# A change to a kernel

A Trainium2 kernel in raw Bass. Each change is traced through the code before it is run; then its result is given, and at the end why.

## The inputs

From the reference program:

~~~python
kernel_name = 'mk_gnn_resnorm_d4_gnn_r8_f2c5f4'
~~~

The reference program's inputs, by name, type and shape:

~~~text
x: float32 [12500, 64]
src: int32 [200000]
dst: int32 [200000]
edge_attr_64: float32 [200000, 64]
edge_type_8: int32 [200000]
edge_weight: float32 [200000]
L0_gnn_W_self: float32 [64, 64]
L0_gnn_W_neigh: float32 [64, 64]
L0_gnn_bias: float32 [64]
L1_gnn_W1: float32 [64, 64]
L1_gnn_b1: float32 [64]
L1_gnn_W2: float32 [64, 64]
L1_gnn_b2: float32 [64]
L2_gnn_W: float32 [64, 128]
L2_gnn_b: float32 [64]
L2_gnn_gamma: float32 [64]
L2_gnn_beta: float32 [64]
L3_gnn_W_self: float32 [64, 64]
L3_gnn_b_self: float32 [64]
L3_gnn_W: float32 [8, 64, 64]
L3_gnn_att_src: float32 [8, 64]
L3_gnn_att_dst: float32 [8, 64]
L3_gnn_bias: float32 [8, 64]
~~~

## The kernel

This version passes the check below. Parts that the changes do not touch are left out, as marked.

~~~python
import concourse.bass as bass
from concourse import mybir
from contextlib import ExitStack
N, E, D, R = 12500, 200000, 64, 8
P, S = 128, 8
GE = P * S
G = -(-E // GE)
EP = G * GE
Q = 4
IT = G // Q
W = 128
NW = -(-N // W)
NP = NW * W
FW = 32
BT = 7
NB = NW // BT
BC = BT * W
# ... lines 18 to 20 left out
HROW = 72
T = EP // P
SG = G // 2
CH = 14
NCH = G // CH
CR = CH * R
H = 64
L = GE + 2 * H
LB = L + 8
LAG = 2 * CH + 4
BODY = 2 * CH
# ... lines 32 to 42 left out
def program(nc, x, src_p, dst_p, type_p, weight_p, dst_f, type_f, dst_c, dst_w, type_w, edge_attr, weights, out):
# ... lines 44 to 46 left out
    x1_d, x2_d, x3_d = dram("x1_d", (NP, D)), dram("x2_d", (NP, D)), dram("x3_d", (NP, D))
    rel_d = dram("rel_d", (NP * R, HROW))
    he_d = dram("he_d", (G, P, S * HROW))
# ... lines 50 to 52 left out
    with ExitStack() as ctx:
        sb = lambda n, s, d=f32: ctx.enter_context(nc.sbuf_tensor(n, s, d))
        ps = lambda n, s: ctx.enter_context(nc.psum_tensor(n, s, f32))
        sem = lambda n: ctx.enter_context(nc.semaphore(n))
        ident, iota = sb("ident", [128, 128]), sb("iota", [128, W])
        fine_col, node_col = sb("fine_col", [128, NP // FW]), sb("node_col", [128, NW])
        half_col = sb("half_col", [128, 2 * NW])
        rel_col = sb("rel_col", [128, R])
# ... lines 61 to 64 left out
        sdw, brow = sb("sdw", [2 * D, 2 * R]), sb("brow", [1, HROW])
        ident_b = sb("ident_b", [HROW + 1, HROW])
        eps_col, root_table = sb("eps_col", [128, 1]), sb("root_table", [128, NS_ROOTS])
        idx = sb("idx", [P, Q, S], i32)
        gat = sb("gat", [P, Q, S, HROW])
        ea = sb("ea", [P, Q, S, D])
        msg = sb("msg", [P, 2, S, HROW])
        oh = sb("oh", [P, 2, S, W])
        dstf, edge_w, typef = [sb(n, [P, G + 1, S]) for n in ("dstf", "edge_w", "typef")]
        trip, trip_s = sb("trip", [128, T * 3]), sb("trip_s", [128, T * 3])
        drow, oht = sb("drow", [128, 2, GE], i16), sb("oht", [128, S * W], bf16)
        toh, sel, sel2 = sb("toh", [P, 2, S, R]), sb("sel", [P, S, 2, 3 * R]), sb("sel2", [P, S, 2])
        own_rel, own_group = sb("own_rel", [CR, 1]), sb("own_group", [CR, CH])
        rec = sb("rec", [P, S * CH])
        sum_t = sb("sum_t", [128, NP + W - FW])
# ... lines 80 to 87 left out
        xs, xt = sb("xs", [128, 2, BT, D]), sb("xt", [128, 2, BC])
        work = sb("work", [128, 4 * LB])
        def part_of(buf, at, *shape):
# ... lines 91 to 93 left out
            flat, names = buf[:, at:at + size], "abc"[:len(shape)]
# ... lines 95 to 101 left out
        tight = lambda buf, n: buf[:, :, :, :].rearrange("p q s c -> p (q s c)")[:, 0:n * S * D]\
            .rearrange("p (q s d) -> p q s d", q=n, s=S)
        got, msg_d = tight(gat, Q), tight(msg, 2)
        pair_of = lambda buf, k, s: buf[:, k, s:s + 2, :].rearrange("p s d -> p (s d)")
# ... lines 106 to 113 left out
        self_h = [part_of(buf, 0, BT, R, D) for buf in (trip, trip_s)]
        self_y = [part_of(buf, BT * R * D, BT, D) for buf in (trip, trip_s)]
        hst = sum_t[:, 0:2 * BT * R * HROW].rearrange("p (u t r c) -> p u t r c", u=2, t=BT, r=R)
# ... lines 117 to 120 left out
        hre = ea[:, :, :, :].rearrange("p q s d -> p (q s d)")[:, 0:2 * S * HROW]
        hre = hre.rearrange("p (u s c) -> p u s c", u=2, s=S)
        spread_of = lambda buf, at, n: buf[0:P, at:at + n * (CH + 2) * R].rearrange("p (s g r) -> p s g r", s=n, r=R)
        wide_most = spread_of(xs[:, :, :, :].rearrange("p u t d -> p (u t d)"), 0, S - 1)
        wide_last = spread_of(trip, 4328, 1)
        wide = [wide_most[:, s, :, :] for s in range(S - 1)] + [wide_last[:, 0, :, :]]
# ... lines 127 to 132 stand in the diff
        any_mask, any_val = [sum_t[:, k * HE:(k + R) * HE].rearrange("p (r e) -> p r e", r=R) for k in (8, 16)]
        any_dst = drow[:, 0, 0:HE]
        any_max, any_self = dtab[:, :, 0:R], dtab[:, :, R:2 * R]
        any_den = part_of(trip_s, 0, NW, R)
        any_col = trip_s[:, NW * R:(NW + 1) * R].unsqueeze(1)
        any_row = ea[0:1, 0, :, :].rearrange("a s d -> a (s d)")[:, 0:HE]
        p_all = ps("p_all", [128, 4, 512])
        p_sum, p_tr = p_all[:, 0:2, :], p_all[:, 2:4, :]
        p_a, p_b = ps("p_a", [128, 2, 512]), ps("p_b", [128, 2, 512])
        p_tr_flat = p_tr[:, :, :].rearrange("p a c -> p (a c)")
        cont = p_all[0:CR, 1:4, :].rearrange("p a c -> p (a c)")[:, 0:LB]
        numbers = p_b[0:P, 1, 512 - W:512]
        turn_bank = {4: [p_tr[:, 0, :], p_tr[:, 1, :]], 5: [p_a[:, 0, :], p_b[:, 1, :]]}
        h_bank = {4: [p_a[:, 0, :], p_a[:, 1, :], p_b[:, 0, :], p_b[:, 1, :]],
                  5: [p_sum[:, 0, :], p_sum[:, 1, :], p_tr[:, 0, :], p_tr[:, 1, :]]}
        sd_bank = [p_sum[:, k, 0:(BT + 1 - k) // 2 * 2 * R].rearrange("p (t c) -> p t c", c=2 * R) for k in range(2)]
        y_bank = [p_a[:, 1, 0:4 * HROW].rearrange("p (t c) -> p t c", c=HROW),
                  p_b[:, 0, 0:3 * HROW].rearrange("p (t c) -> p t c", c=HROW)]
# ... lines 151 to 154 left out
        s_key, s_keyst, s_zero = sem("s_key"), sem("s_keyst"), sem("s_zero")
# ... lines 156 to 167 left out
        s_drused, s_shifted = sem("s_drused"), sem("s_shifted")
        s_near, s_scores, s_laid, s_evict = sem("s_near"), sem("s_scores"), sem("s_laid"), sem("s_evict")
        s_leaky = sem("s_leaky")
        s_gap, s_exp, s_parts, s_back = sem("s_gap"), sem("s_exp"), sem("s_parts"), sem("s_back")
        s_alpha, s_alphad, s_falls = sem("s_alpha"), sem("s_alphad"), sem("s_falls")
# ... lines 173 to 185 left out
        s_sqrt_in, s_sqrt = sem("s_sqrt_in"), sem("s_sqrt")
        roots_upto = {0: 0, 1: 2 * NB, 3: 3 * NB, 5: 4 * NB}
        s_y = {n: sem(f"s_y{n}") for n in (0, 1, 3, 4, 5)}
        s_yst = [sem(f"s_yst{u}") for u in range(2)]
        s_yfree = {n: sem(f"s_yfree{n}") for n in (0, 1, 3, 4, 5)}
        s_table = sem("s_table")
        s_bn, s_bnr = sem("s_bn"), sem("s_bnr")
        s_h, s_hc = [[sem(f"{n}{k}") for k in range(4)] for n in ("s_h", "s_hc")]
        s_sd, s_block, s_redo, s_go = sem("s_sd"), sem("s_block"), sem("s_redo"), sem("s_go")
        s_more = sem("s_more")
        s_vch, s_pch = sem("s_vch"), sem("s_pch")
        s_turn = sem("s_turn")
        every_pass = [*s_idx, *s_gat, *s_free, *s_ea, *s_hest, *s_held, s_pre, s_msg, *s_oh[0], *s_oh[1], *s_oh[2],
                      *s_oh[3], *s_oh[5], *s_agg, *s_sum.values(), s_scan_copy, *s_drow, s_drused, s_shifted,
                      s_near, s_scores, s_laid, s_evict, s_leaky, s_gap, s_exp, s_parts, s_back, s_alpha, s_more, s_zero,
                      *s_xs, *s_xfree, *s_tr.values(), *s_stage.values(), *s_mid.values(), *s_act.values(), *s_mm,
                      s_sqrt_in, s_sqrt, *s_y.values(), *s_yst, *s_yfree.values(), s_table, s_bn, s_bnr,
                      *s_h, *s_hc, s_sd, s_block]
        block = ctx.enter_context(nc.Block())
        class Chain:
            def __init__(self, eng, s):
                self.eng, self.s, self.n = eng, s, 0
            def start(self):
                self.eng.sem_clear(self.s)
# ... lines 210 to 221 left out
        def wait_for(eng, s, v):
            if isinstance(v, int):
                eng.wait_ge(s, v)
            else:
                wait_reg(eng, s, v)
        def behind_the_gather(eng, step):
# ... lines 228 to 233 left out
            for t in range(G - BODY, G + LAG):
                step(t // BODY, t % BODY, t)
        def behind_the_pass(eng, step, more=0):
# ... lines 237 to 241 left out
            for i in range(CH + SETTLE + more):
                step(G // BODY - 2, 2 * BODY + i)
        def block_of(it, c):
            if c < CH + SETTLE:
                return None, None, None
            k, j = (c - CH - SETTLE) // CH, (c - CH - SETTLE) % CH
# ... lines 248 to 252 left out
        def chunk_of(it, i):
            return it * 2 + (i // CH - 1), i % CH
        def group_windows(eng, table, g):
            v = eng.value_load(win[0:1, table, bass.ds(g, 1)], min_val=0, max_val=(NW * G << 16) - 1)
            return eng.snap((v >> 7) & 511), eng.snap((v & 127) + 1), eng.snap(v >> 16)
        def within(v, most):
            return nc.s_assert_within(v, 0, most, skip_runtime_bounds_check_because=(
                "a group's last window holds its largest dst, which is below NP"))
# ... lines 261 to 263 left out
        def two_step(eng, first, second):
            def snap(v):
                return v if isinstance(v, int) else eng.snap(v)
            first(0, 0, 0)
            with eng.Fori(0, NI - 1) as it:
                first(it, 1, snap(it * 2 + 1))
                second(it, 0, snap(it * 2))
                first(snap(it + 1), 0, snap(it * 2 + 2))
                second(it, 1, snap(it * 2 + 1))
            first(NI - 1, 1, NB - 1)
# ... lines 274 to 277 left out
        def turned_tile(u, t):
            return xt[half(t), u, (t // 2) * W:(t // 2 + 1) * W]
# ... lines 280 to 283 left out
        def rows(table, b):
            return table[bass.ds(b * BC, BC), :].rearrange("(t p) d -> p t d", p=W)
        def of_group(buf, g):
            return buf[:, bass.ds(g, 1), :].rearrange("p a s -> p (a s)")
        def bc(ap, *shape):
            return ap.to_broadcast(list(shape))
        def by_tile(ap, width):
            return bc(ap.unsqueeze(2), P, S, width)
# ... lines 292 to 298 left out
        def _(sp):
# ... lines 300 to 302 left out
            sp.dma_start(edge_w[:, 0:G, :].rearrange(flat), weight_p.rearrange(flat)).then_inc(s_load[2], 16)
# ... lines 304 to 317 left out
            sp.dma_start(ident_b[HROW:HROW + 1, :], brow[0:1, :]).then_inc(s_patch, 16)
# ... lines 319 to 332 left out
            def dense_io(n):
# ... lines 334 to 352 left out
                def give(u, it, b, last=False):
                    if n == 2:
                        return
                    wait = wait_reg if not isinstance(b, int) else (lambda e, s, v: e.wait_ge(s, v))
# ... lines 357 to 397 left out
            def pass_io(n):
                def io(it, c):
# ... lines 400 to 418 left out
                    if n < 2 and j == 13:
                        wait_for(sp, s_yst[u], it * 16 + 16 * ((d - CH - SETTLE) // CH // 2 + 1 + NI * stored[n]))
# ... lines 421 to 441 left out
            def near(k):
                sp.dma_start(near_dst_i[:, 0:L], dst_w[bass.ds(k * CR, CR), :]).then_inc(s_near, 16)
                sp.dma_start(near_type_i[:, 0:L], type_w[bass.ds(k * CR, CR), :]).then_inc(s_near, 16)
# ... lines 445 to 447 left out
            sp.wait_ge(s_zero, 3)
            for u in range(2):
                dst_row(u, u)
            def feed(it, i, lo):
                t = it * BODY + i
                a, lo_a = t - LAG, lo - LAG
                if 0 <= lo_a + 1 < G:
                    if lo_a >= 1:
                        wait_for(sp, s_msg, a + 2 * G)
                    if lo_a + 1 >= G - Q:
                        sp.wait_ge(s_free[(lo_a + 1) % Q], 4 * IT + 1)
                    reload((i + 1) % 2, a + 1)
                if lo + 2 < G:
                    wait_for(sp, s_drused, t + 1)
# ... lines 462 to 467 left out
                if j == 2 and CH <= lo < G + CH:
                    if lo >= 2 * CH:
                        wait_for(sp, s_back, k)
                    near(k)
            behind_the_gather(sp, feed)
            with sp.If(out_of_order(sp)):
# ... lines 474 to 478 left out
                sp.dma_start(edge_w[:, 0:G, :].rearrange(flat), weight_p.rearrange(flat)).then_inc(s_any_dma, 16)
# ... lines 480 to 500 left out
                sp.wait_ge(s_zero, 3)
                for u in range(2):
                    dst_row(u, u)
                with sp.Fori(0, IT - 1) as it:
                    for q in range(Q):
                        wait_reg(sp, s_drused, it * Q + (q + 1))
                        dst_row(q % 2, it * Q + (q + 2))
                        refill(3, q, it, key_d)
                for q in range(Q - 2):
                    sp.wait_ge(s_drused, G - Q + q + 1)
# ... lines 511 to 516 left out
                for k in range(3):
                    with sp.Fori(0, G) as g:
                        for h in range(2):
# ... lines 520 to 531 left out
                            if k == 2:
                                sp.dma_start(alpha_d[bass.ds(e, HE)].unsqueeze(0), any_row).then_inc(s_any_dma, 16)
                                sp.wait_ge(s_any_dma, 80)
                sp.dma_start(edge_w[:, 0:G, :], alpha_d.rearrange("(g p s) -> p g s", g=G, p=P)).then_inc(s_alphad, 16)
# ... lines 536 to 546 left out
        def _(pool):
# ... lines 548 to 552 left out
            nc.gpsimd.iota(iota[:, :], pattern=[[1, W]], base=0, channel_multiplier=0, **exact).then_inc(s_const, 1)
# ... lines 554 to 559 left out
            nc.gpsimd.iota(rel_col[:, :], pattern=[[1, R]], base=0, channel_multiplier=0, **exact).then_inc(s_const, 1)
# ... lines 561 to 597 left out
        def _(act):
# ... lines 599 to 606 left out
            nc.scalar.activation(sum_t[0:D + 2, :], bc(blank[0:D + 2, :], D + 2, NP + W - FW), ACT.Copy).then_inc(s_again_exp, 1)
            def stage_in(n, width):
                def copies(it, u, b):
# ... lines 610 to 614 left out
                    nc.scalar.activation(xt[0:D, u, :], p_tr_flat[0:D, 0:BC], ACT.Copy).then_inc(s_stage[n], 1)
# ... lines 616 to 646 left out
            def hidden_rows(u, b):
                wait_for(act, s_mid[1], b + 1)
                for h, bank in ((0, p_a), (1, p_b)):
                    ins = nc.scalar.activation(xt[0:D, u, h * HB:(h + 1) * HB], bank[0:D, 0, 0:HB], ACT.Relu,
# ... lines 651 to 666 left out
            def turn2(u, b):
                wait_for(act, s_mm[2], b + 1)
                wait_for(act, s_tr[2], b + 3)
                nc.scalar.activation(stage[0:D + 1, u, :], p_tr_flat[0:D + 1, 0:BC], ACT.Copy)\
# ... lines 671 to 677 left out
            def layers34():
# ... lines 679 to 686 left out
                act.wait_ge(s_zero, 1)
# ... lines 688 to 690 left out
                def even_tiles(it, u, b):
                    wait_reg(act, s_yfree[4], b + 1)
                    for t in range(0, BT, 2):
                        k, count = h_slot(4, t, b)
                        wait_reg(act, s_h[k], count)
                        nc.scalar.activation(hst[:, u, t, :, 0:D], h_bank[4][k].rearrange("p (r d) -> p r d", r=R), ACT.Copy)\
# ... lines 697 to 700 left out
                act.wait_ge(s_zero, 2)
# ... lines 702 to 704 left out
                act.wait_ge(s_zero, 3)
# ... lines 706 to 710 left out
            def landed(it, i):
                q, t = i % Q, it * BODY + i
                wait_for(act, s_gat[q], it * (128 * BODY // Q) + 128 * (i // Q + 1 + 3 * IT))
                act.dma_start(he_d[bass.ds(t, 1), :, :].rearrange("a p e -> (a p) e"),
                              gat[:, q, :, :].rearrange("p s c -> p (s c)")).then_inc(s_hest[q], 16)
                nc.scalar.activation(score[0:P, bass.ds(t + 1, 1), 0, :].rearrange("p a s -> p (a s)"),
                                     gat[:, q, :, D], ACT.Copy).then_inc(s_scan_copy, 1)
# ... lines 718 to 727 stand in the diff
                ins.then_inc(s_msg, 1)
            to_chunk = lambda buf, at, n: buf[:, at:at + n].rearrange("q (p s) -> q p s", s=S)
            of_turned = lambda bank: bank.rearrange("q (s p) -> q p s", s=S)
            def evict_scores(k):
                wait_for(act, s_laid, k * 2 + 1)
                nc.scalar.activation(to_chunk(edge_s, H, GE), of_turned(p_tr_flat[0:CR, :]), ACT.Copy)
                nc.scalar.activation(to_chunk(edge_s, 0, H), of_turned(p_a[0:CR, 0, 0:H]), ACT.Copy)
                nc.scalar.activation(to_chunk(edge_s, H + GE, H), of_turned(p_a[0:CR, 0, H:2 * H]), ACT.Copy)\
                    .then_inc(s_evict, 1)
            def exponents(k):
                wait_for(act, s_gap, k * 2 + 1)
                nc.scalar.activation(edge_s[:, 0:L], edge_s[:, 0:L], ACT.Exp, scale=-1.0).then_inc(s_exp, 1)
                wait_for(act, s_gap, k * 2 + 2)
                nc.scalar.activation(self_s[:, H:H + GE], self_s[:, H:H + GE], ACT.Exp, scale=-1.0).then_inc(s_exp, 1)
            def store_and_weigh(it, i, lo):
                if LAG <= lo:
                    weigh(it, i, lo - LAG)
                if lo < G:
                    landed(it, i)
                if 1 <= lo <= G:
                    free_slot(*((it, i - 1) if i else (it - 1, BODY - 1)))
                k, j = chunk_of(it, i)
                if CH <= lo < G + CH:
# ... lines 751 to 754 left out
            with act.If(out_of_order(act)):
# ... lines 756 to 759 left out
                with act.Fori(0, IT) as it:
                    for q in range(Q):
                        wait_reg(act, s_pre, it * Q + (q + 1))
                        nc.scalar.activation(msg[:, q % 2, :, 0:D], ea[:, q, :, :], ACT.Relu).then_inc(s_msg, 1)
                        wait_reg(act, s_msg, it * Q + (G + q + 1))
                        act.sem_inc(s_free[q], 1)
                def hidden(it, u, b):
                    wait_reg(act, s_mid[1], b + 1)
                    for h, bank in ((0, p_a), (1, p_b)):
                        ins = nc.scalar.activation(xt[0:D, u, h * HB:(h + 1) * HB], bank[0:D, u, 0:HB], ACT.Relu,
# ... lines 770 to 772 left out
                with act.Fori(0, NI) as it:
                    for u in range(2):
                        b = act.snap(it * 2 + u)
                        wait_reg(act, s_mm[2], b + 1)
                        wait_reg(act, s_tr[2], b + 3)
                        nc.scalar.activation(stage[0:D + 1, u, :], p_tr_flat[0:D + 1, 0:BC], ACT.Copy)\
                            .then_inc(s_stage[2], 1)
                layers34()
                with act.Fori(0, IT) as it:
                    for q in range(Q):
                        t = act.snap(it * Q + q)
# ... lines 784 to 786 left out
                        nc.scalar.activation(score[0:P, bass.ds(t + 1, 1), 0, :].rearrange("p a s -> p (a s)"),
                                             gat[:, q, :, D], ACT.Copy).then_inc(s_scan_copy, 1)
# ... lines 789 to 792 left out
                nc.scalar.activation(any_den, any_self, ACT.Exp).then_inc(s_exp, 1)
                for k in range(2):
                    with act.Fori(0, G) as g:
                        _, cnt, cum = group_windows(act, 1, g)
                        for h in range(2):
                            with act.Fori(0, cnt) as i:
                                wait_reg(act, s_any_gap[k], cum * 2 + cnt * h + i + 1)
                                nc.scalar.activation(any_val, any_val, ACT.Exp).then_inc(s_any_exp[k], 1)
            act.wait_ge(s_sum[5], 1)
            turned_in, root = stage_in(5, HROW), roots(5, 1)
# ... lines 803 to 813 left out
        def _(pe):
            pe.wait_ge(s_const, 2)
            pe.wait_ge(s_cols, 1)
            for c in range(6):
                for a in range(2):
                    at, bank = (c % 2) * G + a * SG, p_b[0:1, 0, :] if c > 3 else p_a[0:1, c // 2, :]
# ... lines 820 to 832 left out
            def sum_pass(n, width, ready, lhs):
                with pe.Fori(0, IT) as it:
                    for q in range(Q):
                        _, cnt, cum = group_windows(pe, 0, it * Q + q)
                        ready(it, q)
                        with pe.Fori(0, cnt) as k:
                            for s in range(S):
                                if s % (S // 2) == 0:
                                    pe.wait_ge(s_oh[n][s // (S // 2)], cum + k + 1)
# ... lines 842 to 912 left out
            def add_up_pairs(n, it, c, rows_of):
# ... lines 914 to 918 left out
                for s in range(0, S, 2):
                    if s % (S // 2) == 0:
                        wait_for(pe, s_oh[n][s // (S // 2)], t + 1)
                    ins = nc.tensor.matmul(p_sum[:, c % 2, 0:2 * W], rows_of(s),
# ... lines 923 to 925 left out
            def turn_block(n, it, c, u, b):
                wait_for(pe, s_xs[u], it * 16 + 16 * ((c - CH - SETTLE) // CH // 2 + 1 + NI * n))
                wait_for(pe, s_stage[n], b + 1)
                transposes(n, D, lambda t: xs[:, u, t, :])
            def pass0(it, c):
                j, b, u = block_of(it, c)
                if live(c):
                    add_up(0, it, c, D + 2, lambda s: msg[:, c % 2, s, 0:D + 2])
                if c == 7:
                    any_falls()
                if c == CH:
# ... lines 937 to 939 left out
                if j == 3:
                    wait_for(pe, s_stage[0], b + 2)
                    wait_for(pe, s_xfree[0], b + 2)
                    for t in range(BT):
                        nc.tensor.matmul(p_a[:, 0, t * D:(t + 1) * D], tile(xt, u, t, D + 1), wt["ws65"][:, :],
                                         start=True, stop=True)
                        ins = nc.tensor.matmul(p_b[:, 0, t * 66:(t + 1) * 66], tile(stage, u, t, 66), wn66[:, :],
                                               start=True, stop=True)
                    ins.then_inc(s_mm[0], 1)
            def pass1(it, c):
# ... lines 950 to 954 left out
                if j == 3:
                    wait_for(pe, s_stage[1], b + 2)
                    wait_for(pe, s_xfree[1], b + 2)
                    for h, bank in ((0, p_a), (1, p_b)):
# ... lines 959 to 963 left out
                if j == 5:
                    wait_for(pe, s_act[1], b + 1)
                    for t in range(BT):
                        ins = nc.tensor.matmul(p_a[:, 0, t * D:(t + 1) * D], tile(xt, u, t, D + 1),
                                               wt["w2b"][:, :], start=True, stop=True)
                    ins.then_inc(s_mm[1], 1)
            def pass2(it, c):
                j, b, u = block_of(it, c)
                if j == 3:
# ... lines 973 to 975 left out
                    for h, bank in ((0, p_a), (1, p_b)):
# ... lines 977 to 989 left out
            def layer3():
                with pe.Fori(0, NI) as it:
                    for u in range(2):
                        b = pe.snap(it * 2 + u)
                        wait_reg(pe, s_mid[3], b + 3)
                        wait_reg(pe, s_xfree[3], b + 1)
                        for t in range(BT):
                            ins = nc.tensor.transpose(p_b[:, u, t * D:(t + 1) * D], tile(xt, u, t, D), ident[0:D, 0:D])
# ... lines 998 to 1008 left out
            def look(t):
                first, cnt, cum = group_windows(pe, 2, t)
                with pe.Fori(0, cnt) as k:
                    wait_reg(pe, s_oh[3][0], cum + k + 1)
                    w = within(first + k * 2, 2 * NW - 1)
                    table = dtab3.rearrange("p w v c k r -> p (w v) (c k r)")[:, bass.ds(w, 1), :]
                    table = table.rearrange("p a e -> p (a e)")
                    for s in range(S):
                        ins = nc.tensor.matmul(p_sum[:, 0, s * 6 * R:(s + 1) * 6 * R], oht_tile[:, :, s], table,
                                               start=True, stop=True)
# ... lines 1019 to 1025 stand in the diff
                ins.then_inc(s_agg[4], 1)
            def turned(to, some_wide, at, some):
                row = some_wide[:, at:at + CH, :].rearrange("p g r -> p (g r)")
                return nc.tensor.matmul(to, row, some, start=True, stop=True)
            def lay_scores(k):
                wait_for(pe, s_scores, k + 1)
# ... lines 1032 to 1038 left out
                ins.then_inc(s_laid, 1)
            def lay_self(k):
                wait_for(pe, s_leaky, k + 1)
                for s in range(S):
                    ins = turned(p_tr_flat[0:CR, s * P:(s + 1) * P], wide_self[:, s, :, :], 0, ident[:, :])
                ins.then_inc(s_laid, 1)
            def back(buf, o):
                part = buf[:, H:H + GE].rearrange("q (p s) -> q p s", s=S)
                for s in range(S):
                    ins = nc.tensor.matmul(p_a[0:P, 1, o + s * CH:o + (s + 1) * CH], part[:, :, s], own_group[:, :],
                                           start=True, stop=True)
                return ins
            def back_exponents(k):
                wait_for(pe, s_exp, k * 2 + 1)
                back(edge_s, 0)
            def back_sums(k):
                wait_for(pe, s_parts, k + 1)
                back(near_dst, S * CH).then_inc(s_back, 1)
            def look_and_sum(it, i, lo):
                t = it * BODY + i
                if lo < G:
                    look(pe.snap(t) if not isinstance(it, int) else t)
                if lo >= LAG:
                    aggregate(t - LAG, i % 2)
                k, j = chunk_of(it, i)
                if j == 1 and 2 * CH <= lo < G + 2 * CH:
                    back_sums(k - 1)
                if CH <= lo < G + CH:
                    for at, piece in ((2, lay_scores), (4, lay_self), (12, back_exponents)):
                        if j == at:
                            piece(k)
            behind_the_gather(pe, look_and_sum)
            with pe.If(out_of_order(pe)):
                pe.sem_inc(s_redo, 1)
                pe.wait_ge(s_go, 1)
                sum_pass(0, D + 2, lambda it, q: wait_reg(pe, s_msg, it * Q + (q + 1)), lambda q, s: msg[:, q % 2, s, 0:D + 2])
                with pe.Fori(0, NI) as it:
                    for u in range(2):
                        b = pe.snap(it * 2 + u)
                        turn_rows(0)(it, u, b)
                        products0(it, u, b)
                sum_pass(1, D, lambda it, q: wait_reg(pe, s_msg, it * Q + (G + q + 1)), lambda q, s: msg[:, q % 2, s, 0:D])
                with pe.Fori(0, NI) as it:
                    for u in range(2):
                        b = pe.snap(it * 2 + u)
# ... lines 1084 to 1088 left out
                with pe.Fori(0, NI) as it:
                    for u in range(2):
                        b = pe.snap(it * 2 + u)
# ... lines 1092 to 1096 left out
                        for h, bank in ((0, p_a), (1, p_b)):
# ... lines 1098 to 1104 left out
                with pe.Fori(0, G) as g:
                    look(g)
# ... lines 1107 to 1111 left out
                sum_pass(5, HROW, lambda it, q: wait_reg(pe, s_msg, it * Q + (2 * G + q + 1)),
                         lambda q, s: msg[:, q % 2, s, :])
            def products5(it, u, b):
                wait_reg(pe, s_stage[5], b + 2)
                wait_reg(pe, s_xfree[5], b + 2)
                for t in range(BT):
                    nc.tensor.matmul(y_bank[t % 2][:, t // 2, :], tile(stage, u, t, HROW + 1), ident_b[:, :],
# ... lines 1119 to 1139 left out
        def _(dve):
# ... lines 1141 to 1156 left out
            vec.memset(xt[D:D + 1, :, :], 1.0)
            vec.memset(msg[:, :, :, D + 1], 1.0).then_inc(s_vconst, 1)
# ... lines 1159 to 1163 left out
            for table, shift in ((0, 5), (1, 7), (2, 6)):
                lo, steps = ends_i[:, 2, :], ends_i[:, 3, :]
# ... lines 1166 to 1180 left out
            for table in range(3):
                first, more, before, upto_g = (wrows[:, 2 * table, :], wrows[:, 2 * table + 1, :],
# ... lines 1183 to 1246 left out
            def half_one_hot(u, g, at, h):
                cut = slice(h * S // 2, (h + 1) * S // 2)
                dst = of_group(dstf, g)[:, cut]
                return vec.scalar_tensor_tensor(
                    out=oh[:, u, cut, :], in0=bc(dst.unsqueeze(2), P, S // 2, W), scalar=fine_col[0:P, bass.ds(at, 1)],
                    in1=bc(numbers.unsqueeze(1), P, S // 2, W), op0=ALU.subtract, op1=ALU.is_equal)
            def sum_windows(n, width, g, first, cnt, cum):
                with dve.Fori(0, cnt) as k:
                    at = dve.snap(within(first + k * (W // FW), (NP - 1) // FW))
                    for h in range(2):
                        half_one_hot(0, g, at, h).then_inc(s_oh[n][h], 1)
                    wait_reg(dve, s_agg[n], cum + k + 1)
                    part = sum_t[0:width, bass.ds(at * FW, W)]
                    vec.tensor_tensor(part, part, p_sum[0:width, 0, 0:W], ALU.add)
            def sum_pass(n, width, prepare, done=None):
# ... lines 1262 to 1264 left out
                with dve.Fori(0, IT) as it:
                    for q in range(Q):
                        g = it * Q + q
                        first, cnt, cum = group_windows(dve, 0, g)
# ... lines 1269 to 1314 left out
            def loaded(n, it, c, u):
                wait_for(dve, s_xs[u], it * 16 + 16 * ((c - CH - SETTLE) // CH // 2 + 1 + NI * n))
            def add_up(n, it, c, width):
# ... lines 1318 to 1322 left out
                part = sum_t[0:width, bass.ds(at * FW, W)]
                return vec.tensor_tensor(part, part, p_sum[0:width, (c - 1) % 2, 0:W], ALU.add)
            def add_up_pairs(n, it, c):
# ... lines 1326 to 1330 left out
                for k in range(2):
                    part = sum_t[half(k), bass.ds(at * FW, W)]
# ... lines 1333 to 1336 left out
            def one_hots(n, it, c):
# ... lines 1338 to 1340 left out
                for h in range(2):
                    half_one_hot(c % 2, g, at, h).then_inc(s_oh[n][h], 1)
# ... lines 1343 to 1428 left out
            def pass2(it, c):
# ... lines 1430 to 1448 left out
                if j == 0:
                    loaded(2, it, c, u)
# ... lines 1451 to 1453 left out
                    vec.tensor_tensor(xd[:, u, :, 0:D], xs[:, u, :, :], bc(dv.unsqueeze(2), 128, BT, D), ALU.mult)\
# ... lines 1455 to 1458 left out
                if j == 4:
                    vec.tensor_copy(sum_t[0:D, nodes(b, HB)], p_a[0:D, 0, 0:HB])
                    vec.tensor_copy(sum_t[0:D, nodes(b, HB, HB)], p_b[0:D, 0, 0:HB]).then_inc(s_mid[2], 1)
# ... lines 1462 to 1473 left out
            def layers34():
# ... lines 1475 to 1487 left out
                def leaky(it, u, b):
                    wait_reg(dve, s_act[3], b + 1)
                    vec.scalar_tensor_tensor(out=xt[0:D, u, :], in0=stage[0:D, u, :], scalar=0.01,
                                             in1=stage[0:D, u, :], op0=ALU.mult, op1=ALU.max).then_inc(s_mid[3], 1)
                two_step(dve, leaky, finish(3, p_b))
                ch.start()
                dve.wait_ge(s_y[3], NB)
                for u in range(2):
                    ch(vec.memset(hst[:, u, :, :, D + 1:HROW], 0.0))
                dve.sem_inc(s_zero, 1)
                with dve.Fori(0, NI) as it:
                    for u in range(2):
                        b = dve.snap(it * 2 + u)
# ... lines 1501 to 1522 left out
                dve.sem_inc(s_zero, 1)
                for v in range(2):
# ... lines 1525 to 1527 left out
                    for part in range(3):
                        ch(vec.tensor_copy(dtab3[:, :, v, :, part, :], table))
                        if part < 2:
                            ch(vec.tensor_tensor(table, table, dtab3[:, :, v, :, part, :], ALU.subtract))
                ch(vec.memset(trip_flat, 0.0))
                dve.sem_inc(s_zero, 1)
            layers34()
# ... lines 1535 to 1544 stand in the diff
                    ch2 = Chain(dve, s_vch)
                    ch2.start()
                    w = dve.snap(within(first + k * 2, 2 * NW - 1))
                    vec.tensor_scalar(oht[:, :], drow[:, u, :], half_col[:, bass.ds(w, 1)], None,
                                      ALU.is_equal).then_inc(s_oh[3][0], 1)
                    meanwhile()
                    wait_reg(dve, s_agg[3], cum + k + 1)
# ... lines 1552 to 1571 stand in the diff
                ch(vec.tensor_tensor(part, part, p_b[0:HROW, 0, 0:W], ALU.add))
            mid = slice(H, H + GE)
            def widen(k):
                by_rel = lambda at, n, c, s, to: bc(score[0:P, bass.ds(k * CH + at, n), c, s:to].rearrange("p g s -> p s g")
                                                    .unsqueeze(3), P, to - s, n, R)
                ch.add(vec.tensor_copy(wide_most, by_rel(0, CH + 2, 0, 0, S - 1)))
                ch.add(vec.tensor_copy(wide_last, by_rel(0, CH + 2, 0, S - 1, S)))
                ch(vec.tensor_copy(wide_self, by_rel(1, CH, 1, 0, S)))
                dve.sem_inc(s_scores, 1)
            def breaks(k):
                ch.add(vec.memset(cont[:, 0:1], 0.0))
                ch.add(vec.memset(cont[:, L:L + 1], 0.0))
                ch(vec.tensor_tensor(cont[:, 1:L], near_dst_i[:, 1:L], near_dst_i[:, 0:L - 1], ALU.is_equal))
                ch(vec.tensor_scalar(cont[:, 0:L + 1], cont[:, 0:L + 1], 1.0, BREAK, ALU.subtract, ALU.mult))
            def others(k):
                wait_for(dve, s_near, k * 32 + 32)
                ch(vec.tensor_scalar(best[:, 0:L], near_type_i[:, 0:L], own_rel[:, 0:1], -BREAK, ALU.not_equal, ALU.mult))
            def own_scores(k):
                wait_for(dve, s_evict, k + 1)
                for at, n, bank in ((H, GE, p_tr_flat[0:CR, :]), (0, H, p_a[0:CR, 0, 0:H]), (H + GE, H, p_a[0:CR, 0, H:2 * H])):
                    part = edge_s[:, at:at + n].rearrange("q (p s) -> q s p", s=S)
                    ch.add(vec.scalar_tensor_tensor(out=part, in0=part, scalar=0.2, in1=bank.rearrange("q (s p) -> q s p", s=S),
                                                    op0=ALU.mult, op1=ALU.max))
                ch.wait()
                dve.sem_inc(s_leaky, 1)
                ch(vec.tensor_tensor(edge_s[:, 0:L], edge_s[:, 0:L], best[:, 0:L], ALU.add))
            def own_self(k):
                wait_for(dve, s_laid, k * 2 + 2)
                by_column = lambda buf: buf[:, mid].rearrange("q (p s) -> q s p", s=S)
# ... lines 1601 to 1611 left out
            def gaps(k):
                vec.scalar_tensor_tensor(out=edge_s[:, 0:L], in0=best[:, 0:L], scalar=-BREAK / 16, in1=edge_s[:, 0:L],
                                         op0=ALU.max, op1=ALU.subtract).then_inc(s_gap, 1)
                vec.scalar_tensor_tensor(out=self_s[:, mid], in0=best[:, mid], scalar=-BREAK / 16, in1=self_s[:, mid],
                                         op0=ALU.max, op1=ALU.subtract).then_inc(s_gap, 1)
            def factors(k):
                ch(vec.tensor_scalar(cont[:, 0:L + 1], cont[:, 0:L + 1], 1.0 / BREAK, 1.0, ALU.mult, ALU.add))
            def sum_so_far(k):
                wait_for(dve, s_exp, k * 2 + 1)
# ... lines 1621 to 1624 left out
            def own_sums(k):
                wait_for(dve, s_exp, k * 2 + 2)
                ch(vec.tensor_tensor(near_dst[:, mid], near_dst[:, mid], self_s[:, mid], ALU.add))
                vec.scalar_tensor_tensor(out=near_dst[:, mid], in0=near_type_i[:, mid], scalar=own_rel[:, 0:1],
                                         in1=near_dst[:, mid], op0=ALU.is_equal, op1=ALU.mult).then_inc(s_parts, 1)
            def weights(k):
                wait_for(dve, s_back, k + 1)
                ch(vec.reciprocal(rec[:, :], p_a[0:P, 1, S * CH:2 * S * CH]))
                grouped = lambda v: v.rearrange("p (s g) -> p g s", s=S)
# ... lines 1634 to 1655 stand in the diff
                        if j == at_step:
                            piece(k - 1)
                if CH <= lo < G + CH:
                    pieces = {1: (widen,), 3: (others,), 4: (own_scores,), 5: (own_self,), 6: (with_self,), 7: (breaks,),
                              8: (most_so_far,), 9: (most_of_all,), 10: (gaps,), 11: (factors,), 12: (sum_so_far,),
                              13: (sum_of_all,)}
# ... lines 1662 to 1665 left out
            add_sums(G - 1, within(group_windows(dve, 0, G - 1)[0], (NP - 1) // FW))
            vec.memset(r1[:, :], 0.0).then_inc(s_sum[4], 1)
            def any_order(k):
                with dve.Fori(0, G) as g:
                    first, cnt, cum = group_windows(dve, 1, g)
                    for h in range(2):
# ... lines 1672 to 1677 left out
                        wide = lambda row: bc(row.unsqueeze(1), 128, R, HE)
                        with dve.Fori(0, cnt) as i:
                            w = dve.snap(within(first + i, NW - 1))
                            node = lambda table: table[:, bass.ds(w, 1), :]
                            column = lambda table: bc(node(table).rearrange("p a r -> p (a r)").unsqueeze(2), 128, R, HE)
# ... lines 1683 to 1685 left out
                            ch2(vec.tensor_tensor(any_mask, wide(any_type), bc(rel_col[:, :].unsqueeze(2), 128, R, HE),
# ... lines 1687 to 1694 left out
                            else:
# ... lines 1696 to 1698 left out
                                wait_reg(dve, s_any_exp[k - 1], cum * 2 + cnt * h + i + 1)
# ... lines 1700 to 1713 left out
            def again(it, q, g):
                wait_reg(dve, s_held[q % 2], it * 32 + 16 * (q // 2 + 1))
                ch.start()
                ch(vec.tensor_tensor(toh[:, 0, :, :], by_tile(of_group(typef, g), R),
                                     bc(rel_col[0:P, :].unsqueeze(1), P, S, R), ALU.is_equal))
                alpha = of_group(edge_w, g)
                vec.tensor_tensor(msg[:, q % 2, :, D:HROW], toh[:, 0, :, :], by_tile(alpha, R), ALU.mult)
                vec.tensor_tensor(msg[:, q % 2, :, 0:D], gat[:, q % 2, :, 0:D], by_tile(alpha, D), ALU.mult)\
# ... lines 1722 to 1724 left out
            with dve.If(out_of_order(dve)):
# ... lines 1726 to 1730 left out
                ch.add(vec.memset(xt[D:D + 1, :, :], 1.0))
                ch(vec.memset(msg[:, :, :, D + 1], 1.0))
                sum_pass(0, D + 2, weighted)
                with dve.Fori(0, NI) as it:
                    for u in range(2):
                        b = dve.snap(it * 2 + u)
                        ch.start()
                        wait_reg(dve, s_mm[0], b + 3)
                        own, nb = bank(p_a, u, D), bank(p_b, u, D + 2)
# ... lines 1740 to 1742 left out
                        ch(vec.tensor_tensor(ya[:, :, :], nb[:, :, 0:D], bc(r1[:, :].unsqueeze(2), 128, BT, D), ALU.mult))
                        ch(vec.tensor_tensor(ya[:, :, :], ya[:, :, :], own, ALU.add))
# ... lines 1745 to 1750 left out
                        ch(vec.tensor_tensor(ya[:, :, :], ya[:, :, :], bc(r1[:, :].unsqueeze(2), 128, BT, D), ALU.mult))
# ... lines 1752 to 1760 left out
                def add_sums(it, u, b):
                    wait_reg(dve, s_tr[1], b + 1)
                    vec.tensor_tensor(stage[0:D, u, :], p_tr_flat[0:D, 0:BC], sum_t[0:D, nodes(b)], ALU.add)\
                        .then_inc(s_stage[1], 1)
                two_step(dve, add_sums, finish(1, p_a))
# ... lines 1766 to 1768 left out
                def scale_rows(it, u, b):
# ... lines 1770 to 1773 left out
                    vec.tensor_tensor(xd[:, u, :, 0:D], xs[:, u, :, :], bc(dv.unsqueeze(2), 128, BT, D), ALU.mult)\
# ... lines 1775 to 1777 left out
                def keep_h(it, u, b):
                    wait_reg(dve, s_mm[2], b + 3)
                    vec.tensor_copy(sum_t[0:D, nodes(b, HB)], p_a[0:D, u, 0:HB])
                    vec.tensor_copy(sum_t[0:D, nodes(b, HB, HB)], p_b[0:D, u, 0:HB]).then_inc(s_mid[2], 1)
                two_step(dve, scale_rows, keep_h)
                layers34()
                dve.wait_ge(s_table, 4)
# ... lines 1785 to 1791 stand in the diff
                ch(vec.memset(dtab[:, :, :], NO_EDGE))
                any_order(0)
                ch.start()
                ch(vec.tensor_tensor(any_max, any_max, any_self, ALU.max))
                ch(vec.tensor_tensor(any_self, any_self, any_max, ALU.subtract))
                dve.sem_inc(s_again_exp, 1)
                dve.wait_ge(s_exp, 1)
# ... lines 1799 to 1804 left out
                sum_pass(5, HROW, again)
# ... lines 1806 to 1808 left out
            vec.memset(stage[D:HROW + 1, :, :], 1.0).then_inc(s_sum[5], 1)
            def scale_self(it, u, b, behind=None, settled=None):
                ch.start()
                wait_reg(dve, s_mid[5], b + 1)
                for k in range(2):
                    ch.add(vec.tensor_scalar(self_w[:, k:BT:2, :], y_bank[k][:, :, D:HROW], -1.0, 1.0, ALU.mult, ALU.add))
# ... lines 1815 to 1819 left out
                for t in range(BT):
                    k, count = h_slot(5, t, b)
                    wait_reg(dve, s_h[k], count)
                    vec.tensor_tensor(self_h[u][:, t, :, :], h_bank[5][k].rearrange("p (r d) -> p r d", r=R),
                                      bc(self_w[:, t, :].unsqueeze(2), 128, R, D), ALU.mult)\
# ... lines 1825 to 1830 left out
            rows5 = lambda r: bc(r[:, :].unsqueeze(2), 128, BT, D)
# ... lines 1832 to 1854 left out
            with dve.Fori(1, NI) as it:
                b = dve.snap(it * 2)
                scale_self(it, 0, b, dve.snap(b - 1), dve.snap(b - 2))
                scale_self(it, 1, dve.snap(b + 1), b, dve.snap(b - 1))
# ... lines 1859 to 1863 left out
def kernel(**inputs):
# ... lines 1865 to 1880 left out
    dst_h, kind_h = around(dst, (-1, 2 * NP)), around(kind, (0, 0))
    windows = lambda a: np.repeat(np.stack([a[g * GE:g * GE + L] for g in range(G)]), R, axis=0)
# ... lines 1883 to 1904 left out
~~~

## The check

Each version is built for the chip and then run in the instruction-level simulator with its race detector on. The run must end, and the outputs must be finite and agree with the reference within bounds. A version can fail by a data race, a semaphore race, a deadlock, NaN or inf, wrong values, a read of memory that it has not written, or a refusal by the build. The simulator fills memory that was never written with NaN and refuses most reads of bytes that still belong to an earlier tile.

## Change 1, to the kernel above

~~~diff
--- before.py
+++ after.py
@@ -127,6 +127,7 @@
         wide_self = ea[:, :, :, :].rearrange("p q s d -> p (q s d)")[:, 2 * S * HROW:2 * S * HROW + S * CR]
         wide_self = wide_self.rearrange("p (s g r) -> p s g r", s=S, r=R)
         oht_tile = oht[:, :].rearrange("n (p s) -> n p s", s=S)
+        mask14, share14 = [xt[:, k, :].rearrange("p (g s r) -> p g s r", g=CH, s=S) for k in range(2)]
         any_cut = [sum_t[:, k * HE:(k + 1) * HE] for k in range(24)]
         any_score, any_self_row, any_type_i = any_cut[0], any_cut[1], any_cut[3].bitcast(i32)
         any_type, any_off, any_alpha = any_cut[4], any_cut[6], any_cut[7]
@@ -718,10 +719,11 @@
             def weigh(it, i, lo_a):
                 a, u = it * BODY + (i - LAG), i % 2
                 if lo_a % CH == 0:
-                    wait_for(act, s_alpha, it * 2 + ((i - LAG) // CH + 1))
+                    wait_for(act, s_more, it * 2 + ((i - LAG) // CH + 1))
                 wait_for(act, s_held[u], it * (8 * BODY) + 16 * ((i - LAG) // 2 + 1))
                 if lo_a >= 2:
                     wait_for(act, s_agg[4], a - 1)
+                nc.scalar.activation(msg[:, u, :, D:HROW], share14[:, lo_a % CH, :, :], ACT.Copy)
                 for s in range(S):
                     ins = nc.scalar.activation(msg[:, u, s, 0:D], hre[:, u, s, 0:D], ACT.Identity,
                                                scale=edge_w[:, bass.ds(a, 1), s])
@@ -1019,7 +1021,7 @@
                     ins.then_inc(s_agg[3], 1)
             def aggregate(a, u):
                 wait_for(pe, s_msg, a + (2 * G + 1))
-                wait_for(pe, s_more, a + 1)
+                wait_for(pe, s_drused, a + LAG)
                 for s in range(S):
                     ins = nc.tensor.matmul(p_b[0:HROW, 0, 0:W], msg[:, u, s, :], oh[:, u, s, :],
                                            start=(s == 0), stop=(s == S - 1))
@@ -1535,10 +1537,12 @@
             dve.wait_ge(s_table, 4)
             ch.add(vec.tensor_copy(numbers, iota[0:P, :]))
             ch(vec.memset(sum_t[0:HROW, :], 0.0))
-            def look(t, u, loaded, meanwhile):
-                first, cnt, cum = group_windows(dve, 2, t)
+            def own_type(t):
                 ch(vec.tensor_tensor(toh[:, 0, :, :], by_tile(of_group(typef, t), R),
                                      bc(rel_col[0:P, :].unsqueeze(1), P, S, R), ALU.is_equal))
+                return toh[:, 0, :, :]
+            def look(t, u, loaded, own, windows, meanwhile):
+                first, cnt, cum = windows
                 wait_for(dve, s_drow[u], loaded)
                 wait_for(dve, s_scan_copy, t + 1)
                 with dve.Fori(0, cnt) as k:
@@ -1552,20 +1556,28 @@
                     ch2(vec.tensor_tensor(
                         sel[:, :, :, :].rearrange("p s c (k r) -> p s (c k) r", k=3),
                         p_sum[0:P, 0, 0:S * 6 * R].rearrange("p (s c r) -> p s c r", s=S, c=6),
-                        bc(toh[:, 0, :, :].unsqueeze(2), P, S, 6, R), ALU.mult))
+                        bc(own.unsqueeze(2), P, S, 6, R), ALU.mult))
                     ch2(vec.tensor_reduce(out=sel2[:, :, :], in_=sel[:, :, :, :], op=ALU.add, axis=AX.X))
                     part = score[0:P, bass.ds(t + 1, 1), :, :].rearrange("p a c s -> p s (a c)")
                     ch2(vec.tensor_tensor(part, part, sel2[:, :, :], ALU.add))
                 dve.sem_inc(s_drused, 1)
                 ch.start()
-            def shares(a, u):
-                ch(vec.tensor_tensor(toh[:, 1, :, :], by_tile(of_group(typef, a), R),
-                                     bc(rel_col[0:P, :].unsqueeze(1), P, S, R), ALU.is_equal))
-                vec.tensor_tensor(msg[:, u, :, D:HROW], toh[:, 1, :, :], by_tile(of_group(edge_w, a), R), ALU.mult)\
-                    .then_inc(s_more, 1)
+            def chunk_of_groups(buf, a):
+                return buf[:, bass.ds(a, CH), :].rearrange("p g s -> p (g s)")
+            def chunk_masks(t):
+                ch(vec.tensor_tensor(mask14.rearrange("p g s r -> p (g s) r"),
+                                     bc(chunk_of_groups(typef, t).unsqueeze(2), P, CH * S, R),
+                                     bc(rel_col[0:P, :].unsqueeze(1), P, CH * S, R), ALU.is_equal))
+            def chunk_shares(a):
+                of_relation = share14.rearrange("p g s r -> p r (g s)")
+                for r in range(R):
+                    ins = vec.scalar_tensor_tensor(out=of_relation[:, r, :], in0=chunk_of_groups(typef, a), scalar=float(r),
+                                                   in1=chunk_of_groups(edge_w, a), op0=ALU.is_equal, op1=ALU.mult)
+                ins.then_inc(s_more, 1)
             def one_hot(a, u, at):
                 for h in range(2):
-                    half_one_hot(u, a, at, h)
+                    ins = half_one_hot(u, a, at, h)
+                return ins
             def add_sums(a, at):
                 wait_for(dve, s_agg[4], a + 1)
                 part = sum_t[0:HROW, bass.ds(at * FW, W)]
@@ -1634,22 +1646,40 @@
                 vec.tensor_tensor(edge_w[:, bass.ds(k * CH, CH), :], grouped(p_a[0:P, 1, 0:S * CH]), grouped(rec[:, :]),
                                   ALU.mult).then_inc(s_alpha, 1)
                 wait_for(dve, s_alpha, k + 1)
+            known, looked = {}, {}
+            def first_of(a):
+                return within(group_windows(dve, 0, a)[0], (NP - 1) // FW)
             def look_share_and_scan(it, i, lo):
                 t, u = it * BODY + i, i % 2
                 a, lo_a = t - LAG, lo - LAG
+                snapped = lambda v: v if isinstance(it, int) else dve.snap(v)
+                if i == 0:
+                    known.clear()
+                    looked.clear()
                 ch.start()
                 if lo_a >= 1:
-                    add_sums(a - 1, within(group_windows(dve, 0, a - 1)[0], (NP - 1) // FW))
-                if lo_a >= 0:
-                    shares(a, u)
-                ahead = lambda: None
-                if 0 <= lo_a + 1 < G:
-                    at = within(group_windows(dve, 0, a + 1)[0], (NP - 1) // FW)
-                    ahead = lambda: one_hot(a + 1, 1 - u, at)
+                    add_sums(a - 1, known.pop(lo_a - 1) if lo_a - 1 in known else first_of(a - 1))
+                if lo_a >= 0 and lo_a % CH == 0:
+                    chunk_shares(snapped(a))
+                if lo < G and lo % CH == 0:
+                    chunk_masks(snapped(t))
+                if 0 <= lo_a + 1 < G and lo_a + 1 not in known:
+                    known[lo_a + 1] = first_of(a + 1)
+                def ahead(last=False):
+                    if 0 <= lo_a + 1 < G:
+                        ins = one_hot(a + 1, 1 - u, known[lo_a + 1])
+                        if last:
+                            ins.then_inc(s_drused, 1)
+                    if i + 1 < BODY:
+                        if lo + 1 < G:
+                            looked[lo + 1] = group_windows(dve, 2, t + 1)
+                        if 0 <= lo_a + 2 < G:
+                            known[lo_a + 2] = first_of(a + 2)
                 if lo < G:
-                    look(dve.snap(t) if not isinstance(it, int) else t, u, it * (8 * BODY) + 16 * (i // 2 + 1), ahead)
+                    windows = looked.pop(lo) if lo in looked else group_windows(dve, 2, t)
+                    look(snapped(t), u, it * (8 * BODY) + 16 * (i // 2 + 1), mask14[:, lo % CH, :, :], windows, ahead)
                 else:
-                    ahead()
+                    ahead(True)
                 k, j = chunk_of(it, i)
                 if 2 * CH <= lo < G + 2 * CH:
                     for at_step, piece in ((0, own_sums), (2, weights)):
@@ -1785,7 +1815,8 @@
                 with dve.Fori(0, G // 2) as it:
                     for u in range(2):
                         ch.start()
-                        look(dve.snap(it * 2 + u), u, it * 16 + 16, lambda: None)
+                        t = dve.snap(it * 2 + u)
+                        look(t, u, it * 16 + 16, own_type(t), group_windows(dve, 2, t), lambda: None)
                 vec.memset(r1[:, :], 0.0).then_inc(s_sum[4], 1)
                 ch.start()
                 dve.wait_ge(s_alphad, 32)
~~~

### Trace

1. Hunks in diff order.
- `mask14, share14`: two views of `xt[:, k, :]`, each [128, 14, 8, 8]; 14·8·8 = 896 = `BC`.
- `weigh` (ACT): the per-chunk wait moves from `s_alpha` to `s_more`; a new ACT copy goes from `share14[:, lo_a % CH]` to `msg[:, u, :, D:HROW]`.
- `aggregate` (PE): `s_more >= a + 1` becomes `s_drused >= a + LAG`. The matmul target stays `p_b[0:HROW, 0, 0:W]`.
- `look` (DVE): the mask is passed in, and the window registers are passed in.
- `shares` is removed; `chunk_masks` and `chunk_shares` run once per 14 groups, and `s_more` counts chunks.
- `look_share_and_scan`: window values are cached in `known` and `looked`; `ahead(True)` increments `s_drused` in the tail.
- Redo branch: `own_type(t)` and fresh windows are passed to `look`.

2. Constants: G = ceil(200000/1024) = 196, CH = 14, BODY = 28, LAG = 32. Steps run t = 0..227 with a = t − 32, and the tail is `range(G - BODY, G + LAG)` = 168..227. `look` runs while t < 196, so steps 196..227 aggregate a = 164..195 with no `look`.

3. New operands. `share14[:, lo_a % CH, :, :]` is [128, 8, 8], matching `msg[:, u, :, 64:72]`, both in SBUF. `chunk_of_groups` gives 112 contiguous elements, and the output `of_relation[:, r, :]` is 112 elements at step 8. Largest start: t = 182, and 182 + 14 = 196 fits `[P, G + 1, S]`. Nothing here is an illegal ScalarE or VectorE operand.

4. Could `xt` still be needed? The ones row `xt[D:D+1]` is re-memset in the redo branch, and the layer 5 products take the ones from `stage`, set by `vec.memset(stage[D:HROW + 1, :, :], 1.0)`. Some aliases and `xt` users are in left-out lines, so nothing further is claimed there.

5. Does `share14` hold data before ACT reads it? For a = 0 (t = 32), `weigh` waits for `s_more >= 1`, given by the r = 7 instruction of `chunk_shares(0)`. The weights for chunk 0 come from `weights(0)` at k = 1, j = 2, i.e. t = 30, and DVE there executes `wait_for(dve, s_alpha, k + 1)`. In general a = 14m is reached at t = 14m + 32, while `weights(m)` runs at 14m + 30.

6. Is the single `share14` buffer overwritten too early? At t = 46 `chunk_shares(14)` comes after `add_sums(13)`, which waits for `s_agg[4] >= 14`. Aggregate 13 waited for the `s_msg` of `weigh(13)`, whose copy of row 13 stands earlier on ACT. ScalarE's queue is strict FIFO as the Trainium skill's PSUM page states, and the increment sits on the last instruction. The old row has been read.

7. `msg` on ACT: for a ≥ 2, `wait_for(act, s_agg[4], a - 1)` covers aggregate a − 2, the last reader of that half. For a = 0 and 1 the `s_more` wait follows all earlier DVE work.

8. Caches. Key `lo_a + 2` written at one step is the next step's `lo_a + 1`, and two steps later it is popped as `lo_a - 1`. At i = 0 both dictionaries are cleared, and i = 27 prefetches nothing, so no value crosses a loop back edge. The registers are loaded inside `dve.Fori(0, cnt)`; `cnt` is `(v & 127) + 1`, so the body runs at least once. Whether the builder objects to such use after the loop is not shown.

9. Does `s_drused` cover `oh`? `one_hot(a)` is issued in step a + 31. For t < 196 it precedes the chained `ch2` waits and `dve.sem_inc(s_drused, 1)`, so the count there is a + 32 = a + LAG. In the tail, `ahead(True)` at t = 196 raises 196 to 197 on the one-hot of 165. Aggregate 165 waits for 197. The one-hot data is therefore ordered.

10. The removed wait had another effect. Formerly `shares(a, u)` stood after `add_sums(a - 1, ...)` in the DVE step, so `s_more >= a + 1` also told PE that `p_b` bank 0 had been drained of group a − 1. What replaces that? `p_b[0:HROW, 0, 0:W]` has no second slot: aggregate a writes with `start=(s == 0)` the same columns that `add_sums(a - 1)` reads in `p_b[0:HROW, 0, 0:W]`.

11. First and middle trips, t < 196. PE runs `look(t)` before `aggregate(t - LAG)`. `look(t)` waits for `s_oh[3][0]`, incremented by the `oht` instruction of DVE's `look(t)`, which follows `add_sums(a - 1)` and its `ch(...)` wait. For t = 33, aggregate 1 is thus behind `add_sums(0)`; for t = 100, aggregate 68 is behind `add_sums(67)`. The overwrite is ordered here by `look`.

12. Tail, t = 196. PE skips `look`. Aggregate 164 waits for `s_drused >= 196`, met by the `sem_inc` ending DVE step 195. `add_sums(163)` is the first work of DVE step 196, after that increment.
Its other wait is `s_msg` for a = 164. `weigh(164)` waits for `s_agg[4] >= 163` and `s_held[0]`; 164 % 14 = 10, so no `s_more` wait applies. `s_held` comes from SP's reload, which waits for `s_msg` and `s_free`. None requires `add_sums(163)`.

13. Is that only a boundary case? At t = 197 aggregate 165 waits for 197, incremented in DVE step 196; `add_sums(164)` starts in step 197. The count again precedes the read. Other PE waits in the tail (`lay_scores`, `lay_self`, `back_exponents`, `back_sums`) fall only on some steps, ending with `back_sums` at t = 211 (`2 * CH <= lo < 224`, j = 1). The `s_more` waits help only at a = 168 and 182. For t = 225, aggregate 193 waits for `s_drused >= 225` from step 224 while `add_sums(192)` belongs to step 225. Nothing orders the pair.

14. Consequence: TensorE may write bank 0 of `p_b`, partitions 0..71, while VectorE reads those bytes, or before it does. The PSUM page of the Trainium skill makes a TensorE write and a VectorE access to one bank and quadrant a collision unless software guards it; in-order execution on either engine gives no order between the two.

15. Deadlock, briefly: DVE step t gives `s_more` before waiting for `s_scan_copy`, and PE's new count comes from DVE step t − 1. No cycle appears in the printed waits.

16. Weighing: the buffer reuse in `share14` and `msg` is covered, and the counters match. The unordered overwrite of `p_b` bank 0 against `add_sums` in the tail exists structurally on nearly every step after t = 195, so the race detector is expected to report it; wrong sums would be only a later symptom. The forecast is a data race.

Verdict before the run: it fails with a data race (chance of passing: 6 in 100).

### Result

The version failed with a data race.

~~~text
PsumBankConflict: PSUM bank conflict (core 0): DVE READ(p_b) and the earlier PE WRITE(p_b) both use PSUM bank 6, partitions 0-31, and nothing orders them: the earlier instruction is PE instruction #7759 and engine DVE is only synchronized with PE instructions through #7751.
Prior Instruction I-20325 :  PE Matmult out=[dt.float32@p_b_set:[[1024, 72], [1, 128]]] in=[dt.float32@oh_set+896:[[2048, 128], [1, 128]], dt.float32@msg_set+504:[[1152, 128], [1, 72]]] start_tensor_calc=False stop_tensor_calc=True tile_size=(128, 128) tile_position=(0, 0)  update:S[s_agg4]++1
Current Instruction I-41667 : DVE TensorTensor out=[dt.float32@sum_t_set:R[DVE_tmp_41676][[12640, 72], [1, 128]]] in=[dt.float32@sum_t_set:R[DVE_tmp_41676][[12640, 72], [1, 128]], dt.float32@p_b_set:[[1024, 72], [1, 128]]] op=AluOpType.add  update:S[s_vch]++1
~~~

## Trying a fix

Steps 12 and 13 found it. The DVE READ of `p_b` is `add_sums(a - 1)`; PE #7759 is the last matmul of `aggregate(a)`, eight after #7751, which DVE awaited. From `t = 196`, PE needs a count given after that read.

~~~diff
--- before.py
+++ after.py
@@ -1061,4 +1061,6 @@
                 if lo < G:
                     look(pe.snap(t) if not isinstance(it, int) else t)
+                if lo >= G:
+                    wait_for(pe, s_drused, t + 1)
                 if lo >= LAG:
                     aggregate(t - LAG, i % 2)
@@ -1660,4 +1662,6 @@
                 if lo_a >= 1:
                     add_sums(a - 1, known.pop(lo_a - 1) if lo_a - 1 in known else first_of(a - 1))
+                if lo >= G:
+                    dve.sem_inc(s_drused, 1)
                 if lo_a >= 0 and lo_a % CH == 0:
                     chunk_shares(snapped(a))
@@ -1666,9 +1670,7 @@
                 if 0 <= lo_a + 1 < G and lo_a + 1 not in known:
                     known[lo_a + 1] = first_of(a + 1)
-                def ahead(last=False):
+                def ahead():
                     if 0 <= lo_a + 1 < G:
-                        ins = one_hot(a + 1, 1 - u, known[lo_a + 1])
-                        if last:
-                            ins.then_inc(s_drused, 1)
+                        one_hot(a + 1, 1 - u, known[lo_a + 1])
                     if i + 1 < BODY:
                         if lo + 1 < G:
@@ -1680,5 +1682,5 @@
                     look(snapped(t), u, it * (8 * BODY) + 16 * (i // 2 + 1), mask14[:, lo % CH, :, :], windows, ahead)
                 else:
-                    ahead(True)
+                    ahead()
                 k, j = chunk_of(it, i)
                 if 2 * CH <= lo < G + 2 * CH:
~~~

Each tail step now raises `s_drused` to `t + 1` after the chained wait of `add_sums(a - 1)`, and PE needs that count before `aggregate(a)`. Step 227 also gets its count. `one_hot(a)` stands one step earlier on DVE, so it is covered too. No cycle arises, since `add_sums(a - 1)` needs only the previous aggregate. The remaining risk is a second fault in layer 5 or the redo branch, likely around `xt`, which the stopped run never reached. Chance of passing: 83 in 100.

The patched version passed the check.

The run confirms that the tail count after `add_sums(a - 1)` removes the reported race and deadlocks nothing; the patched version was not run on a chip. It cures the fault and gives up only the unsafe overlap of that read with aggregate a. The forecast's "chained wait" rests on left-out lines of `Chain`, so it is likely. In the tail `wait_for(pe, s_drused, a + LAG)` is now redundant.

## Why change 1 failed

One accumulator without a second slot must be read before the next group restarts it, and semaphores must order two engines on one bank and quadrant. The first half is in the code, the second on the PSUM page of the Trainium skill. Before the change `wait_for(pe, s_more, a + 1)` protected these lines. A run on the chip could go wrong too: that page gives status 1004 and wrong data for an overlap (not run).

The trace in hindsight. Steps 10 to 13 decided it: the lost `s_more` wait, the cover by `look`, and the gap from t = 196.

Two details are false, both in step 12. First: "the `sem_inc` ending DVE step 195". In `look` that `sem_inc` is followed by `ch.start()`, and step 195 has j = 13, for which `sum_of_all` is listed; DVE work therefore still separates the increment from `add_sums(163)`, which widens the gap. Second, the step has the reload wait for `s_free`: in the printed `feed` that wait stands under `lo_a + 1 >= G - Q`, which is 192, so it does not apply to group 164. The step's conclusion is unchanged.

These counts hold when recounted: 196 groups, the tail 168 to 227, `s_more` waits for groups 168 and 182, last `back_sums` at t = 211. The patched version keeps the window caches and passed, which settles step 8's builder doubt for that build. Step 4 left the `xt` users in left-out lines open; the passing run reports no fault there.

To carry over. When a per-group semaphore wait is replaced by a coarser or earlier count, list every buffer the old wait released, here a single PSUM accumulator, and recheck each on every trip, with special care for the tail trips, where another wait that covered it may be skipped.
